# A change to a kernel

A Trainium2 kernel in raw Bass. Each change is traced through the code before it is run; then its result is given, and at the end why.

## The inputs

The reference program's inputs, by name, type and shape:

~~~text
x: float32 [1250, 512]
src: int32 [40000]
dst: int32 [40000]
edge_type_4: int32 [40000]
L0_gnn_self_W: float32 [512, 512]
L0_gnn_self_b: float32 [512]
L0_gnn_rel_W: float32 [4, 512, 512]
L0_gnn_rel_b: float32 [4, 512]
L0_gnn_ln1_w: float32 [512]
L0_gnn_ln1_b: float32 [512]
L0_gnn_W1: float32 [512, 1024]
L0_gnn_b1: float32 [1024]
L0_gnn_W2: float32 [1024, 512]
L0_gnn_b2: float32 [512]
L0_gnn_ln2_w: float32 [512]
L0_gnn_ln2_b: float32 [512]
L0_mix_Wq: float32 [512, 512]
L0_mix_bq: float32 [512]
L0_mix_Wk: float32 [512, 512]
L0_mix_bk: float32 [512]
L0_mix_Wv: float32 [512, 512]
L0_mix_bv: float32 [512]
L0_mix_Wp: float32 [512, 512]
L0_mix_bp: float32 [512]
L0_ffn_w_gate: float32 [1408, 512]
L0_ffn_w_up: float32 [1408, 512]
L0_ffn_w_down: float32 [512, 1408]
~~~

## The kernel

This version passes the check below. Parts that the changes do not touch are left out, as marked.

~~~python
from contextlib import ExitStack
import numpy as np
import concourse.bass as bass
from concourse import mybir
F32, F32R, F16, I32 = mybir.dt.float32, mybir.dt.float32r, mybir.dt.float16, mybir.dt.int32
ALU, ACT, AX = mybir.AluOpType, mybir.ActivationFunctionType, mybir.AxisListType
EPS = 1e-5
N, D, E, R, HEADS = 1250, 512, 40000, 4, 8
P = 128
T, NT = 10, 125
C = D // P
DH = D // HEADS
FF1, FFN = 2 * D, 1408
K1, KF = FF1 // P, FFN // P
GROUPS_PER_TILE, GW = 4, 32
G = T * GROUPS_PER_TILE
ETILES = (E + P - 1) // P
EB = (ETILES + P - 1) // P
ROUND, HALF = 10, 5
KEY = 2048
NO_DST = 4095.0
XSCALE = 1024.0
CH = [(0, 418), (418, 834), (834, 1250)]
CHW = 418
def program(nc, a, out):
    x, src, dst, typ = a["x"], a["src"], a["dst"], a["edge_type_4"]
    xg = nc.dram_tensor("xn_parts", (N, 2 * D), F16).ap()
    top = ExitStack()
    with top:
        def sem(name):
            return top.enter_context(nc.semaphore(name))
        def tensors(stack):
            return lambda name, shape, dt=F32: stack.enter_context(nc.sbuf_tensor(name, shape, dt))
        bank = [top.enter_context(nc.psum_tensor(f"bank{i}", [P, 512], F32)) for i in range(8)]
        sb = tensors(top)
        ident = sb("ident", [P, P])
        epsc = sb("epsc", [P, 1])
        bmask = sb("bmask", [P, P])
        st = ExitStack()
        sb = tensors(st)
        ctxbd = sb("ctxbd", [P, 4, P])
        ksumbd = sb("ksumbd", [P, 4, P])
        st.close()
        sb = tensors(top)
        wrawP = [sb(f"wrawP{s}", [P, C * P]) for s in range(2)]
        pair = sb("pair", [P, 2, P])
        b1c = sb("b1c", [P, K1])
        lnst = sb("lnst", [NT, T, 6])
        lnst4 = sb("lnst4", [NT, T, C, 6])
        lnmv = sb("lnmv", [NT, T, 2])
        lnsd = sb("lnsd", [NT, T])
        lnrs = sb("lnrs", [NT, T])
        lnsh = sb("lnsh", [NT, T])
        st = ExitStack()
        sb = tensors(st)
        wrawA = [sb(f"wrawA{s}", [P, K1 * P]) for s in range(2)]
        tmpA = [sb(f"tmpA{s}", [P, CHW]) for s in range(2)]
        at = sb("at", [P, CHW])
        b2 = sb("b2", [NT, D])
        st.close()
        sb = tensors(top)
        yx = sb("yx", [NT, T, D])
        qs = sb("qs", [P, 5, KF])
        low = ExitStack()
        sb = tensors(low)
        xn = sb("xn", [NT, T, D])
        qT = sb("qT", [P, C, N])
        st = ExitStack()
        sb = tensors(st)
# ... lines 70 to 88 left out
        sb = tensors(st)
        ST = sb("ST", [P, C, R, P])
# ... lines 91 to 116 left out
        A = sb("A", [P, 4, GW])
# ... lines 118 to 131 left out
        sb = tensors(st)
# ... lines 133 to 135 left out
        sb = tensors(up)
# ... lines 137 to 142 left out
        sb = tensors(st)
        bcast2 = {n: sb("c_" + n, [NT, D]) for n in ("ln2_w", "ln2_b", "bp")}
# ... lines 145 to 147 left out
        sb = tensors(st)
# ... lines 149 to 151 left out
        sb = tensors(up)
# ... lines 153 to 163 left out
        sb = tensors(st)
# ... lines 165 to 171 left out
        N_CONSTS = 9
        QSTEPS = 8
        N_BOUND = 5 + 4 * EB
        s = {}
        def S(name):
            if name not in s:
                s[name] = sem(name)
            return s[name]
        xg_stored = [S("xg_stored0"), S("xg_stored1")]
        gathered = [S(f"gathered{k}") for k in range(ROUND)]
        PER_TILE = dict(
# ... lines 183 to 187 left out
        def cur(name, i, k=1):
            return PER_TILE[name] * (i + 1) + k
        def prev(name, i):
            return PER_TILE[name] * (i + 1)
        def start_credit(eng, names):
            for n in names:
                eng.sem_inc(S(n), PER_TILE[n])
        def transposes(dst_bank, src_of, n, rows, cols, width):
            for c in range(n):
                last = nc.tensor.transpose(dst_bank[0:cols, c * width:c * width + rows], src_of(c), ident[0:rows, 0:rows])
            return last
        def bview(b, n, w):
            return b[:, 0:n * w].rearrange("p (c w) -> p c w", c=n)
        TS, QK, SPS, AGG, CTX = bank[1], (bank[2], bank[3]), bank[4], bank[5], (bank[6], bank[7])
        TP = bank[0]
        SUMT = (TS, bank[3], TS, TS)
        CNT = bank[0][:, 504:505]
        DEG = bank[0][0:NT, 506:508]
        MARK = bank[0][:, 508:509]
        CREDIT = 4
        PASS_COUNTS = dict(loaded=0) | {k: CREDIT for k in ("whi", "wlo", "mm", "wT", "quant", "outT", "backT", "backed", "used")}
        class Pass:
            def __init__(self, name, U, K, src, raw, h, l, act, mode, q=None, outT=None):
                self.name, self.U, self.K, self.src, self.raw, self.h, self.l = name, U, K, src, raw, h, l
                self.act, self.mode, self.q, self.outT = act, mode, q, outT
# ... lines 213 to 224 left out
            def s(self, what, slot):
                return S(f"{self.name}_loaded{slot}" if what == "loaded" else f"pass_{what}{slot}")
            def cur(self, what, u, k=None):
                m = self.per[what]
                return u * m + (self.base[what] + (m if k is None else k))
            def prev(self, what, u):
                return u * self.per[what] + self.base[what]
        w1_src = lambda u, sl: a["L0_gnn_W1"].rearrange("(c p) f -> p c f", p=P)[:, :, bass.ds((2 * u + sl) * P, P)]
        w2_src = lambda u, sl: a["L0_gnn_W2"].rearrange("(c p) f -> p c f", p=P)[:, :, bass.ds((2 * u + sl) * P, P)]
        wp_src = lambda u, sl: a["L0_mix_Wp"][bass.ds((2 * u + sl) * P, P), :]
        gu_src = lambda u, sl: a[("L0_ffn_w_gate", "L0_ffn_w_up")[sl]][bass.ds(u * P, P), :]
        wd_src = lambda u, sl: a["L0_ffn_w_down"][bass.ds((2 * u + sl) * P, P), :]
        W1 = Pass("w1", 4, C, w1_src, wrawA, whA, wlA, (x1h, x1l), "gelu")
        W2 = Pass("w2", 2, K1, w2_src, wrawA, whA, wlA, (gh, gl), "w2", outT=outTA)
        WP = Pass("wp", 2, C, wp_src, wrawP, whA, wlA, (x1h, x1l), "mix", outT=outTA)
        GU = Pass("gu", KF, C, gu_src, wrawF, whF, wlF, (nh, nl), "gateup", q=wqF)
        WD = Pass("wd", 2, KF, wd_src, wrawD, whD, wlD, (hh, hl), "down", q=wqD, outT=outTD)
        TB = (bank[6], bank[7])
        XB = bank[3:6]
        MB = ((bank[0], bank[1], bank[2]), (bank[3], bank[4], bank[5]))
        PLO_W1 = 2 + 3 * 2 * W1.U
        LN2_HALF = T // 2
        ATTN_AT = [(0, 1), (1, 0), (1, 2)]
        def quant_at(p, u, sl, k):
            tiles_before = 2 * (p.base["quant"] - CREDIT)
            return u * (2 * QSTEPS) + ((tiles_before + sl + 1) * QSTEPS + k)
        def f32(v):
            return v.bitcast(F32)
        def pass_credit(eng, whats):
            for w in whats:
                for sl in range(2):
                    eng.sem_inc(S(f"pass_{w}{sl}"), CREDIT)
        CHAIN = [(p, u, sl) for p in (W2, WP) for u in range(p.U) for sl in range(2)]
        DOWN = [(WD, u, sl) for u in range(WD.U) for sl in range(2)]
        BACK = [(0, 4), (4, 8), (8, 10)]
        def tb_of(p, sl, ci):
            return (sl * len(p.chunks) + ci) % 2
        block = top.enter_context(nc.Block())
        @block.sync
        def _(sp):
            xv = x.rearrange("(t p) f -> p t f", p=NT)
            sp.dma_start(xn[0:112, :, :], xv[0:112, :, :]).then_inc(S("x_loaded"), 16)
            sp.dma_start(xn[112:NT, :, :], xv[112:NT, :, :]).then_inc(S("x_loaded"), 16)
            sp.wait_ge(S("epad"), 1)
            full = (EB - 1) * P
# ... lines 270 to 285 left out
            sp.dma_start(selfW[:, :, :], a["L0_gnn_self_W"].rearrange("(c p) f -> p c f", p=P)).then_inc(S("selfW_loaded"), 16)
            sp.dma_start(b1c[:, :], a["L0_gnn_b1"].rearrange("(c p) -> p c", p=P), allow_slow_non_contiguous=True).then_inc(S("biases_loaded"), 16)
            sp.wait_ge(S("wT_ps"), 3 * C)
            sp.wait_ge(S("bound_int"), 1)
# ... lines 290 to 294 left out
            def load(p, u, sl):
                sp.wait_ge(p.s(p.raw_free, sl), p.prev(p.raw_free, u))
                dst_ap = p.raw[sl][:, 0:p.K * P]
                if not p.transposed:
                    dst_ap = dst_ap.rearrange("p (k f) -> p k f", k=p.K)
                sp.dma_start(dst_ap, p.src(u, sl)).then_inc(p.s("loaded", sl), 16)
            def load_pass(p):
                with sp.Fori(0, p.U) as u:
                    for sl in range(2):
                        load(p, u, sl)
            def row(v):
                return a[v].rearrange("(o f) -> o f", o=1).broadcast_to([NT, D])
            sp.dma_start(b2[:, :], row("L0_gnn_b2")).then_inc(S("b2_loaded"), 16)
            load_pass(W1)
            load_pass(W2)
            sp.wait_ge(S("pair_ready"), W1.U)
            load_pass(WP)
            for sl in range(2):
                sp.wait_ge(W2.s("wlo", sl), W2.cur("wlo", W2.U - 1))
            sp.dma_start(yx[0:112, :, :], xv[0:112, :, :]).then_inc(S("x_again"), 16)
            sp.dma_start(yx[112:NT, :, :], xv[112:NT, :, :]).then_inc(S("x_again"), 16)
            for sl in range(2):
                sp.wait_ge(W2.s("mm", sl), W2.cur("mm", W2.U - 1))
            for n in bcast2:
                sp.dma_start(bcast2[n][:, :], row("L0_mix_bp" if n == "bp" else "L0_gnn_" + n)).then_inc(S("bias2_loaded"), 16)
            load_pass(GU)
            load(WD, 0, 0)
            for sl in range(2):
                sp.wait_ge(GU.s("mm", sl), GU.cur("mm", GU.U - 1))
            load(WD, 0, 1)
            for u in range(1, WD.U):
# ... lines 326 to 328 left out
            for o in range(2 * WD.U):
                sp.wait_ge(WD.s("backed", o % 2), WD.cur("backed", o // 2))
                sp.dma_start(ov[0:112, :, o * P:(o + 1) * P], yx[0:112, :, o * P:(o + 1) * P]).then_inc(S("out_stored"), 16)
                sp.dma_start(ov[112:NT, :, o * P:(o + 1) * P], yx[112:NT, :, o * P:(o + 1) * P]).then_inc(S("out_stored"), 16)
            sp.wait_ge(S("out_stored"), 16 * 4 * WD.U)
        @block.gpsimd
        def _(pool):
# ... lines 336 to 338 left out
            nc.gpsimd.memset(bmask[:, :], 0.0).then_inc(S("consts_mem"), 1)
            pool.wait_ge(S("consts_mem"), 2)
            nc.gpsimd.affine_select(out=ident[:, :], in_=ident[:, :], compare_op=ALU.not_equal, fill=1.0, base=0,
                                    pattern=[[-1, P]], channel_multiplier=1).then_inc(S("consts_iota"), 1)
# ... lines 343 to 346 left out
            nc.gpsimd.iota(gmi[:, :, :], pattern=[[-1, 4], [0, GW]], base=0, channel_multiplier=1).then_inc(S("consts_iota"), 1)
            pool.wait_ge(S("bound_int"), 1)
            pool.wait_ge(S("edge_out"), 2)
            for k in range(2):
                pool.wait_ge(xg_stored[k], 16 * T // 2)
            n = pool.alloc_register("gather_round")
            pool.reg_mov(n, 0)
            with pool.Fori(0, G) as g:
                lo = pool.value_load(bounds[0:1, bass.ds(g, 1)], min_val=0, max_val=ETILES)
                hi = pool.value_load(bounds[0:1, bass.ds(g + (G + 1), 1)], min_val=0, max_val=ETILES)
                with pool.Fori(lo, hi, ROUND) as tb:
                    m = pool.snap(n, min_val=0, max_val=G * 33)
                    for h in range(2):
                        pool.wait_ge(S("slots_used"), m * ROUND + HALF * (h + 1))
                        nc.gpsimd.tensor_copy(idx[:, h, :], srcT[:, bass.ds(tb + HALF * h, HALF)]).then_inc(S("idx_ready"), 1)
                        pool.wait_ge(S("idx_ready"), m * 2 + (h + 1))
                        pool.sem_inc(S("pool_passed"), 1)
                        for k in range(HALF):
                            slot = HALF * h + k
                            nc.gpsimd.indirect_dma_start(
                                out=ring[:, slot, :], out_offset=None, in_=xg[:, :],
                                in_offset=bass.IndirectOffsetOnAxis(ap=idx[:, h, k:k + 1], axis=0)).then_inc(gathered[slot], 16)
                    pool.reg_add(n, n, 1)
            G_ = nc.gpsimd
            pool.wait_ge(S("b2_loaded"), 16)
            pool.wait_ge(S("x1c_ps"), T)
            for t in range(T):
                G_.tensor_tensor(xn[:, t, :], xn[:, t, :], b2[:, :], ALU.add).then_inc(S("b2_added"), 1)
            with pool.Fori(0, W1.U) as u:
                for sl in range(2):
                    for ch, (n0, n1) in enumerate(CH):
                        g = (bass.ds(2 * u + sl, 1), slice(n0, n1))
                        pool.wait_ge(S("phi"), 6 * u + (3 * sl + ch + 1))
                        G_.tensor_tensor(gl[:, g[0], g[1]].rearrange("p o n -> p (o n)"), tmpA[(3 * sl + ch) % 2][:, 0:n1 - n0],
                                         f32(gh[:, g[0], g[1]]).rearrange("p o n -> p (o n)"), ALU.subtract).then_inc(S("plo"), 1)
            for pr in range(C):
                pool.wait_ge(S("attn_hi"), pr + 1)
                G_.tensor_tensor(x1l[:, pr, :], qT[:, pr, :], f32(x1h[:, pr, :]), ALU.subtract).then_inc(S("attn_lo"), 1)
            pool.wait_ge(S("bias2_loaded"), 48)
            G_.tensor_tensor(bcast2["bp"][:, :], bcast2["bp"][:, :], bcast2["ln2_b"][:, :], ALU.add).then_inc(S("bias_sum"), 1)
            pool.wait_ge(S("bias_sum"), 1)
            def quantised(p, u, sl):
                pool.wait_ge(S("quant_step"), quant_at(p, u, sl, QSTEPS))
                w, wq = p.raw[sl][:, 0:p.K * P], p.q[sl][:, 0:p.K * P]
                G_.tensor_tensor(wq, wq, w, ALU.add).then_inc(p.s("quant", sl), 1)
            def ln2_affine(t0, t1_):
                for t in range(t0, t1_):
                    pool.wait_ge(S("ln2_rows"), t + 1)
                    G_.tensor_tensor(xn[:, t, :], xn[:, t, :], bcast2["ln2_w"][:, :], ALU.mult).then_inc(S("ln2_scaled"), 1)
                    pool.wait_ge(S("ln2_scaled"), t + 1)
                    G_.tensor_tensor(xn[:, t, :], xn[:, t, :], bcast2["bp"][:, :], ALU.add).then_inc(S("ln2_ready"), 1)
            ln2_affine(0, LN2_HALF)
            quantised(GU, 0, 0)
            ln2_affine(LN2_HALF, T)
            quantised(GU, 0, 1)
            def gateup(u, last):
                if not last:
                    quantised(GU, u + 1, 0)
                    quantised(GU, u + 1, 1)
                else:
                    quantised(WD, 0, 0)
                for ch, (n0, n1) in enumerate(CH):
                    pool.wait_ge(S("sil"), 3 * u + (ch + 1))
                    G_.tensor_tensor(hl[:, bass.ds(u, 1), n0:n1].rearrange("p o n -> p (o n)"), sg[ch][:, 0:n1 - n0],
                                     f32(hh[:, bass.ds(u, 1), n0:n1]).rearrange("p o n -> p (o n)"), ALU.subtract).then_inc(S("plo"), 1)
            with pool.Fori(0, GU.U - 1) as u:
                gateup(u, False)
            gateup(GU.U - 1, True)
            quantised(WD, 0, 1)
# ... lines 416 to 419 left out
        def _(act):
            start_credit(act, ["xs_ready", "xT_ready", "q_exp", "k_exp", "qT_saved", "S_saved", "ST_saved", "sd_ready"])
            pass_credit(act, ["whi", "outT", "used"])
            act.wait_ge(S("ln0_stats"), T + 1)
            nc.scalar.activation(lnsd[:, :], lnmv[:, :, 1], ACT.Sqrt, bias=epsc[0:NT, 0:1]).then_inc(S("ln0_sd"), 1)
            def save_w(n, c):
                act.wait_ge(S("wT_ps"), n * C + c + 1)
                nc.scalar.copy(wqkv[:, c, n, :], bank[(n * C + c) % 4][:, :]).then_inc(S("wT_saved"), 1)
# ... lines 428 to 430 left out
            for t in range(T):
                act.wait_ge(S("xn_rows"), t + 1)
                if t >= 2:
                    act.wait_ge(xg_stored[t % 2], 16 * (t // 2))
                nc.scalar.activation(xgst[:, t % 2, 0:D], xn[:, t, :], ACT.Identity, scale=XSCALE).then_inc(S("xhi_ready"), 1)
            for c in range(C):
                save_w(2, c)
            def copy_rows(t):
                nc.scalar.copy(xs[:, :], xn[:, bass.ds(t, 1), :].rearrange("p o f -> p (o f)")).then_inc(S("xs_ready"), 1)
            def tail_sd(i):
                act.wait_ge(S("var_ready"), cur("var_ready", i))
                nc.scalar.activation(sd[:, :], mv[:, 1:2], ACT.Sqrt, bias=epsc[0:NT, 0:1]).then_inc(S("sd_ready"), 1)
            def tile(i, first):
                def save_S(j):
                    act.wait_ge(S("group_done"), cur("group_done", i, j + 1))
                    if j == 0:
                        act.wait_ge(S("cnt_ready"), prev("cnt_ready", i))
                    nc.scalar.copy(cntb[:, j:j + 1], CNT).then_inc(S("S_saved"), 1)
                    nc.scalar.activation(S_sb[:, j % 2, :], SPS[:, :], ACT.Copy, scale=1.0 / XSCALE).then_inc(S("S_saved"), 1)
                def save_ST(j):
                    act.wait_ge(S("ST_ps"), cur("ST_ps", i, j + 1))
                    nc.scalar.copy(ST[:, :, :, GW * j:GW * (j + 1)],
                                   SUMT[j][:, :].rearrange("p (c t d) -> p c t d", c=C, t=R)).then_inc(S("ST_saved"), 1)
                save_S(0)
                save_S(1)
                act.wait_ge(S("xnT_ps"), cur("xnT_ps", i))
                act.wait_ge(S("self_ps"), prev("self_ps", i))
                nc.scalar.copy(xT[:, :, :], bview(TP, C, NT)).then_inc(S("xT_ready"), 1)
                if not first:
# ... lines 460 to 483 left out
            def weights_hi(p, u, sl):
                for ci, (k0, k1) in enumerate(p.chunks):
                    if p.transposed:
                        act.wait_ge(p.s("wT", sl), p.cur("wT", u, ci + 1))
                        source = TB[tb_of(p, sl, ci)][:, 0:(k1 - k0) * P]
                    else:
                        act.wait_ge(p.s("loaded", sl), p.cur("loaded", u))
                        source = p.raw[sl][:, 0:p.K * P]
                    if ci == 0:
                        act.wait_ge(p.s("mm", sl), p.prev("mm", u))
                    nc.scalar.copy(p.h[sl][:, k0 * P:k1 * P], source).then_inc(p.s("whi", sl), 1)
            def results(p, u, sl):
                for ch, (n0, n1) in enumerate(CH):
                    w = n1 - n0
                    if p.mode == "gelu":
                        act.wait_ge(p.s("mm", sl), p.cur("mm", u, ch + 1))
                        b = (3 * sl + ch) % 2
                        act.wait_ge(S("plo"), 6 * u + 3 * sl + ch + 1 )
                        act.sem_inc(S("act_passed"), 1)
                        nc.scalar.activation(tmpA[b][:, 0:w], MB[sl][ch][:, 0:w], ACT.Gelu,
                                             bias=b1c[:, bass.ds(2 * u + sl, 1)]).then_inc(p.s("used", sl), 1)
                        act.wait_ge(p.s("used", sl), p.cur("used", u, ch + 1))
                        nc.scalar.copy(gh[:, bass.ds(2 * u + sl, 1), n0:n1].rearrange("p o n -> p (o n)"), tmpA[b][:, 0:w]).then_inc(S("phi"), 1)
                    elif p.mode == "gateup":
                        if sl == 0:
                            act.wait_ge(p.s("mm", 0), p.cur("mm", u, ch + 1))
                            act.wait_ge(S("plo"), 3 * u + (PLO_W1 - 2 + ch))
                            nc.scalar.activation(sg[ch][:, 0:w], MB[0][ch][:, 0:w], ACT.Silu).then_inc(p.s("used", 0), 1)
                        else:
                            act.wait_ge(p.s("used", 1), p.cur("used", u, ch + 1))
                            nc.scalar.copy(hh[:, bass.ds(u, 1), n0:n1].rearrange("p o n -> p (o n)"), sg[ch][:, 0:w]).then_inc(S("sil"), 1)
                    else:
                        act.wait_ge(p.s("mm", sl), p.cur("mm", u, ch + 1))
                        if ch == 0:
                            if sl == 0:
                                act.wait_ge(p.s("backT", 1), p.prev("backT", u))
                            else:
                                act.wait_ge(p.s("backT", 0), p.cur("backT", u))
                        nc.scalar.copy(p.outT[:, n0:n1], MB[sl][ch][:, 0:w]).then_inc(p.s("outT", sl), 1)
            def no_work(p, u, sl):
                pass
            def run(p, following, behind=None):
                def body(u, last):
                    weights_hi(p, u, 1)
                    results(p, u, 0)
                    weights_hi(*(following if last else (p, u + 1, 0)))
                    results(p, u, 1)
                    if behind and not last:
                        behind(u + 1)
                with act.Fori(0, p.U - 1) as u:
                    body(u, False)
                body(p.U - 1, True)
            def chain(tiles, following=None, beside=no_work):
                for tile_, nxt in zip(tiles, tiles[1:] + [following]):
                    if nxt:
                        weights_hi(*nxt)
                    if tile_[0] is W2:
                        beside(*tile_)
                    results(*tile_)
                    if tile_[0] is WP:
                        beside(*tile_)
            def pair_operands(u):
                act.wait_ge(S("attn_ps"), 3 * u + 3)
                nc.scalar.copy(pair[:, 0, :], ksumbd[:, bass.ds(u, 1), :].rearrange("p o f -> p (o f)"))
                nc.scalar.copy(pair[:, 1, :], ctxbd[:, bass.ds(u, 1), :].rearrange("p o f -> p (o f)")).then_inc(S("pair_ready"), 1)
            def attention_hi(u, sl):
                if (u, sl) == (0, 0):
                    act.wait_ge(S("attn_full"), 3 * C + 1)
                    for k in range(2):
                        act.wait_ge(W1.s("mm", k), W1.cur("mm", W1.U - 1))
                nc.scalar.copy(x1h[:, 2 * u + sl, :], qT[:, 2 * u + sl, :]).then_inc(S("attn_hi"), 1)
            def ln2_rows(u, sl):
                if (u, sl) == (0, 0):
                    act.wait_ge(S("ln2_stats"), T)
                    nc.scalar.activation(lnsd[:, :], lnmv[:, :, 1], ACT.Sqrt, bias=epsc[0:NT, 0:1]).then_inc(S("ln2_sd"), 1)
                if u == 0:
                    act.wait_ge(S("ln2_shift"), 1)
                    for t in range(LN2_HALF * sl, LN2_HALF * (sl + 1)):
                        nc.scalar.activation(xn[:, t, :], xn[:, t, :], ACT.Identity, bias=lnsh[:, t:t + 1],
                                             scale=lnrs[:, t:t + 1]).then_inc(S("ln2_rows"), 1)
            def beside_chain(p, u, sl):
                (attention_hi if p is W2 else ln2_rows)(u, sl)
            pair_operands(0)
            weights_hi(W1, 0, 0)
            for t in range(T):
                act.wait_ge(S("x1c_ps"), t + 1)
                nc.scalar.copy(x1h[:, :, t * NT:(t + 1) * NT], bview(XB[t % 3], C, NT)).then_inc(S("x1c_hi"), 1)
            act.wait_ge(S("biases_loaded"), 16 * 11)
            run(W1, (W2, 0, 0), pair_operands)
            chain(CHAIN, (GU, 0, 0), beside_chain)
            act.wait_ge(S("ln3_stats"), T)
            nc.scalar.activation(lnsd[:, :], lnmv[:, :, 1], ACT.Sqrt, bias=epsc[0:NT, 0:1]).then_inc(S("ln3_sd"), 1)
            for t in range(T):
                act.wait_ge(S("n3c_ps"), t + 1)
                nc.scalar.copy(nh[:, :, t * NT:(t + 1) * NT], bview(XB[t % 3], C, NT)).then_inc(S("n3c_hi"), 1)
            run(GU, (WD, 0, 0))
            chain(DOWN)
        @block.tensor
        def _(pe):
            pe.sem_inc(S("attn_ps"), 3)
            start_credit(pe, ["xnT_ps", "q_ps", "k_ps", "v_ps", "self_ps", "qT_ps", "ctx_done", "group_done", "ST_ps", "rel_done"])
            pe.sem_inc(S("slots_used"), ROUND)
            pass_credit(pe, ["mm", "wT", "backT"])
            pe.wait_ge(S("consts_iota"), 1)
            def weights_T(n):
                pe.wait_ge(S(f"w{'qkv'[n]}_loaded"), 16)
                for c in range(C):
                    k = n * C + c
                    if k >= 4:
                        pe.wait_ge(S("wT_saved"), k - 3)
                    transposes(bank[k % 4], lambda b: wstage[:, n, b, c * P:(c + 1) * P], C, P, P, P).then_inc(S("wT_ps"), 1)
# ... lines 595 to 613 left out
            def relations(i, r0, r1):
                for r in range(r0, r1):
                    for c in range(C):
                        nc.tensor.matmul(AGG[0:NT, :], ST[:, c, r, 0:NT], relW[:, r * C + c, :], start=r + c == 0, stop=False)
            def relation_biases(i):
                pe.wait_ge(S("A_ready"), cur("A_ready", i))
                av = A[:, :, :].rearrange("p g d -> p (g d)")[:, 0:NT]
                nc.tensor.matmul(AGG[0:NT, :], av, relb[:, :], start=False, stop=True)
                nc.tensor.matmul(DEG, av, ones[:, :], start=True, stop=True, skip_group_check=True).then_inc(S("rel_done"), 1)
            def tile(i, first):
                def neighbours(j):
# ... lines 625 to 628 left out
                    if j == 0:
                        pe.wait_ge(S("qT_saved"), prev("qT_saved", i))
                    if j == 2:
                        pe.wait_ge(S("xT_ready"), cur("xT_ready", i))
# ... lines 633 to 649 left out
                def sums_T(j):
                    pe.wait_ge(S("S_saved"), 2 * (i * 4 + j) + 10)
                    transposes(SUMT[j], lambda c: S_sb[:, j % 2, c * P:(c + 1) * P], C, P, P, P).then_inc(S("ST_ps"), 1)
                def project(b, w, name):
                    for c in range(C):
                        last = nc.tensor.matmul(b[0:NT, :], xT[:, c, :], w(c), start=c == 0, stop=c == C - 1)
                    last.then_inc(S(name), 1)
# ... lines 657 to 704 left out
            def to_columns(name, ready, ch):
                t0 = 0 if ch == 0 else -(-CH[ch - 1][1] // NT)
                t1_ = -(-CH[ch][1] // NT)
                for t in range(t0, t1_):
                    ready(t)
                    if t >= 3:
                        pe.wait_ge(S(name + "_hi"), t - 2)
                        pe.wait_ge(S(name + "_lo"), t - 2)
                    transposes(XB[t % 3], lambda c: xn[:, t, c * P:(c + 1) * P], C, NT, P, NT).then_inc(S(name + "_ps"), 1)
                for part in ("_hi", "_lo"):
                    pe.wait_ge(S(name + part), t1_)
# ... lines 716 to 737 left out
            def attention(u, ch):
                n0, n1 = CH[ch]
                if ch == 0:
                    pe.wait_ge(S("pair_ready"), u + 1)
                pe.wait_ge(S("attn_nd"), 3 * u + (ch + 1))
                q = qT[:, bass.ds(u, 1), n0:n1].rearrange("p o n -> p (o n)")
                nc.tensor.matmul(TB[0][:, 0:n1 - n0], pair[:, 0, :], q, start=True, stop=True)
                nc.tensor.matmul(TB[1][:, 0:n1 - n0], pair[:, 1, :], q, start=True, stop=True).then_inc(S("attn_ps"), 1)
            def nothing(*_):
                pass
# ... lines 748 to 787 left out
            def run(p, following, before):
                def weights_at(*tile_):
                    return dict(after=lambda ch: weights_T2(*tile_, 0) if ch == 1 else None,
                                amid=lambda ch: weights_T2(*tile_, 1) if ch == 2 else None)
                def body(u, last, before=nothing):
                    products(p, u, 0, before, **weights_at(p, u, 1))
                    products(p, u, 1, **weights_at(*(following if last else (p, u + 1, 0))))
                body(0, False, before)
                with pe.Fori(1, p.U - 1) as u:
                    body(u, False)
                body(p.U - 1, True)
            def chain(tiles, before, following=None):
                for i, tile_ in enumerate(tiles):
                    last_tile = tiles[i - 1] if i else None
                    nxt = tiles[i + 1] if i + 1 < len(tiles) else following
                    def amid(ch):
                        if ch == 1 and last_tile:
                            back(*last_tile, 1, tile_)
                        if ch == 2 and nxt:
                            weights_T2(*nxt, 1, last_tile)
                    def after(ch):
                        if ch == 0 and last_tile:
                            back(*last_tile, 0, tile_)
                        if ch == 1 and nxt:
                            weights_T2(*nxt, 0, last_tile)
                    products(*tile_, before[tile_[0]] if tile_[1:] == (0, 0) else nothing, amid, after)
                for part in range(2):
                    back(*tiles[-1], part, following)
            def before_w1(ch):
                to_columns("x1c", x1_tile_ready, ch)
                if ch == 1:
                    pe.wait_ge(S("ctx_bd_ready"), 1)
            def x1_tile_ready(t):
                pe.wait_ge(S("x1_ready"), cur("x1_ready", t))
                if t == 2:
                    pe.wait_ge(S("y_ready"), cur("y_ready", T - 1))
            def before_w2(ch):
                pe.wait_ge(S("phi"), 3 * 2 * W1.U - 2 + ch)
                pe.wait_ge(S("plo"), PLO_W1 - 2 + ch)
            def before_wp(ch):
                if ch == 0:
                    pe.wait_ge(S("attn_hi"), C)
                    pe.wait_ge(S("attn_lo"), C)
            def before_gu(ch):
                to_columns("n3c", lambda t: pe.wait_ge(S("n3_rows"), t + 1), ch)
            def before_wd(ch):
                missing = 2 if ch == 0 else 0
                pe.wait_ge(S("sil"), 3 * GU.U - missing)
                pe.wait_ge(S("plo"), PLO_W1 + 3 * GU.U - missing)
# ... lines 837 to 844 left out
        def _(dve):
            V = nc.vector
# ... lines 847 to 857 left out
            def const(ins):
                ins.then_inc(S("consts_vec"), 1)
# ... lines 860 to 887 left out
            def bound(ins, wait=True):
                bv[0] += 1
                ins.then_inc(S("bound_val"), 1)
                if wait:
                    dve.wait_ge(S("bound_val"), bv[0])
# ... lines 893 to 946 left out
            def heads(v):
                return v[:, :].rearrange("p (h e) -> p h e", h=HEADS)
            def over(v):
                return v[:, :].rearrange("p (h o) -> p h o", o=1).broadcast_to([NT, HEADS, DH])
            def tail(i):
# ... lines 952 to 962 left out
                dve.wait_ge(S("sd_ready"), cur("sd_ready", i))
                V.reciprocal(rs[:, :], sd[:, :]).then_inc(S("tail_step"), 1)
                dve.wait_ge(S("tail_step"), cur("tail_step", i, 5))
                V.tensor_scalar(y1[:, :], y1[:, :], mv[:, 0:1], rs[:, 0:1], ALU.subtract, ALU.mult).then_inc(S("tail_step"), 1)
                dve.wait_ge(S("tail_step"), cur("tail_step", i, 6))
                V.tensor_tensor(y1[:, :], y1[:, :], bcast["ln1_w"][:, :], ALU.mult).then_inc(S("tail_step"), 1)
                dve.wait_ge(S("tail_step"), cur("tail_step", i, 7))
                V.tensor_tensor(xn[:, bass.ds(i, 1), :].rearrange("p o f -> p (o f)"), y1[:, :], bcast["ln1_b"][:, :],
                                ALU.add).then_inc(S("x1_ready"), 1)
            def tile(i, first):
                def shifted(b, name, z, mx, k):
                    dve.wait_ge(S(name + "_ps"), cur(name + "_ps", i))
                    V.tensor_tensor(z[:, :], b[0:NT, :], bcast["b" + name][:, :], ALU.add).then_inc(S(name + "_biased"), 1)
                    dve.wait_ge(S(name + "_biased"), cur(name + "_biased", i))
                    V.reduce_max(mx[:, :], heads(z), AX.X).then_inc(S("soft_step"), 1)
                    dve.wait_ge(S("soft_step"), cur("soft_step", i, k))
                    V.tensor_tensor(heads(z), heads(z), over(mx), ALU.subtract).then_inc(S(name + "_shift"), 1)
                def normed(name, z, sm, k):
                    dve.wait_ge(S(name + "_exp"), cur(name + "_exp", i))
                    V.reduce_sum(sm[:, :], heads(z), AX.X).then_inc(S("soft_step"), 1)
                    dve.wait_ge(S("soft_step"), cur("soft_step", i, k))
                    V.reciprocal(sm[:, :], sm[:, :]).then_inc(S("soft_step"), 1)
                    dve.wait_ge(S("soft_step"), cur("soft_step", i, k + 1))
                    V.tensor_tensor(heads(z), heads(z), over(sm), ALU.mult).then_inc(S(name + "_soft"), 1)
                onehots(i * 4 + 1)
                onehots(i * 4 + 2)
                if not first:
                    tail(i - 1)
                onehots(i * 4 + 3)
                dve.wait_ge(S("qT_ps"), prev("qT_ps", i))
                shifted(QK[0], "q", qf, mxq, 1)
                dve.wait_ge(S("ctx_done"), prev("ctx_done", i))
                shifted(QK[1], "k", kf, mxk, 2)
                normed("q", qf, smq, 3)
# ... lines 997 to 999 left out
                V.tensor_tensor(vf[:, :, 0:P], QK[0][0:NT, :].rearrange("p (a b) -> p a b", a=4),
                                bcast["bv"][:, :].rearrange("p (a b) -> p a b", a=4), ALU.add).then_inc(S("v_biased"), 1)
                dve.wait_ge(S("self_ps"), cur("self_ps", i))
                V.tensor_tensor(t1[:, :], QK[1][0:NT, :], bcast["self_b"][:, :], ALU.add).then_inc(S("self_added"), 1)
                dve.wait_ge(S("self_added"), cur("self_added", i))
                V.tensor_tensor(t1[:, :], t1[:, :], xn[:, bass.ds(i, 1), :].rearrange("p o f -> p (o f)"), ALU.add).then_inc(S("tail_step"), 1)
                dve.wait_ge(S("S_saved"), cur("S_saved", i, 8))
                V.transpose(cntT[:, :], cntb[:, :]).then_inc(S("cnt_ready"), 1)
                dve.wait_ge(S("cnt_ready"), cur("cnt_ready", i))
                V.tensor_tensor(A[:, :, :], gmask[:, :, :], cntT[:, :].rearrange("p (o d) -> p o d", o=1).broadcast_to([P, 4, GW]),
                                ALU.mult).then_inc(S("A_ready"), 1)
            tile(0, True)
            with dve.Fori(1, T) as i:
# ... lines 1013 to 1020 left out
            def columns_lo(name, hi, lo, t):
                dve.wait_ge(S(name + "_hi"), t + 1)
                nodes = slice(t * NT, (t + 1) * NT)
                V.tensor_tensor(lo[:, :, nodes], bview(XB[t % 3], C, NT), f32(hi[:, :, nodes]), ALU.subtract).then_inc(S(name + "_lo"), 1)
            def weights_lo(p, u, sl):
                for ci, (k0, k1) in enumerate(p.chunks):
                    dve.wait_ge(p.s("whi", sl), p.cur("whi", u, ci + 1))
                    source = TB[tb_of(p, sl, ci)][:, 0:(k1 - k0) * P] if p.transposed else p.raw[sl][:, 0:p.K * P]
                    V.tensor_tensor(p.l[sl][:, k0 * P:k1 * P], source, f32(p.h[sl][:, k0 * P:k1 * P]), ALU.subtract).then_inc(p.s("wlo", sl), 1)
            def quantise(p, u, sl):
                step = S("quant_step")
                at_step = lambda k: quant_at(p, u, sl, k)
                w, wq, K = p.raw[sl], p.q[sl], p.K
                groups = [(k, slice(k * P, (k + 1) * P)) for k in range(K)]
                dve.wait_ge(p.s("loaded", sl), p.cur("loaded", u))
                dve.wait_ge(p.s("wT", sl), p.prev("wT", u))
                dve.wait_ge(step, at_step(0))
                V.tensor_reduce(qs[:, 0, 0:K], w[:, 0:K * P].rearrange("p (k f) -> p k f", k=K), AX.X, ALU.add,
                                apply_absolute_value=True).then_inc(step, 1)
                dve.wait_ge(step, at_step(1))
                V.tensor_scalar(qs[:, 1, 0:K], qs[:, 0, 0:K], 1.0 / P, EPS, ALU.mult, ALU.add).then_inc(step, 1)
                dve.wait_ge(step, at_step(2))
                for n, m in enumerate((0.5, -0.5, -1.0)):
                    V.tensor_scalar(qs[:, 2 + n, 0:K], qs[:, 1, 0:K], m, None, ALU.mult).then_inc(step, 1)
                dve.wait_ge(step, at_step(5))
                for k, g in groups:
                    last = V.tensor_scalar(wq[:, g], w[:, g], qs[:, 2, k:k + 1], None, ALU.is_gt)
                last.then_inc(step, 1)
                dve.wait_ge(step, at_step(6))
                for k, g in groups:
                    last = V.scalar_tensor_tensor(wq[:, g], w[:, g], qs[:, 3, k:k + 1], wq[:, g], ALU.is_lt, ALU.subtract)
                last.then_inc(step, 1)
                dve.wait_ge(step, at_step(7))
                for k, g in groups:
                    last = V.scalar_tensor_tensor(wq[:, g], wq[:, g], qs[:, 4, k:k + 1], w[:, g], ALU.mult, ALU.subtract)
                last.then_inc(step, 1)
            def attention(u, ch):
                n0, n1 = CH[ch]
                w = n1 - n0
                dve.wait_ge(S("attn_ps"), 3 * u + (3 + ch + 1))
                dve.wait_ge(S("attn_full"), 3 * u + (ch + 1))
                V.reciprocal(at[:, 0:w], TB[0][:, 0:w]).then_inc(S("attn_rd"), 1)
                dve.wait_ge(S("attn_rd"), 3 * u + (ch + 1))
                V.tensor_tensor(at[:, 0:w], TB[1][:, 0:w], at[:, 0:w], ALU.mult).then_inc(S("attn_nd"), 1)
                dve.wait_ge(S("attn_nd"), 3 * u + (ch + 2))
                q = qT[:, bass.ds(u, 1), n0:n1].rearrange("p o n -> p (o n)")
                V.tensor_tensor(q, q, at[:, 0:n1 - n0], ALU.add).then_inc(S("attn_full"), 1)
            def results(p, u, sl):
                if p.mode == "gelu":
                    for ch in ((0,), (1, 2))[sl]:
                        attention(u, ch)
                elif p.mode == "gateup":
                    if sl == 0:
                        return
                    for ch, (n0, n1) in enumerate(CH):
                        w = n1 - n0
                        dve.wait_ge(p.s("used", 0), p.cur("used", u, ch + 1))
                        dve.wait_ge(p.s("mm", 1), p.cur("mm", u, ch + 1))
                        V.tensor_tensor(sg[ch][:, 0:w], MB[1][ch][:, 0:w], sg[ch][:, 0:w], ALU.mult).then_inc(p.s("used", 1), 1)
                else:
                    rows = xn if p.mode == "w2" else yx
                    for q, (t0, t1_) in enumerate(BACK):
                        dve.wait_ge(p.s("backT", sl), p.cur("backT", u, q + 1))
                        r = rows[:, t0:t1_, bass.ds((2 * u + sl) * P, P)]
                        V.tensor_tensor(r, r, TB[q % 2][0:NT, 0:(t1_ - t0) * P].rearrange("p (t f) -> p t f", f=P),
                                        ALU.add).then_inc(p.s("backed", sl), 1)
            def no_work(p, u, sl):
                pass
            def run(p, following):
                def body(u, last):
                    if p.q:
                        quantise(*(following if last else (p, u + 1, 0)))
                    weights_lo(p, u, 1)
                    results(p, u, 0)
                    if p.q and not last:
                        quantise(p, u + 1, 1)
                    weights_lo(*(following if last else (p, u + 1, 0)))
                    results(p, u, 1)
                with dve.Fori(0, p.U - 1) as u:
                    body(u, False)
                body(p.U - 1, True)
            def chain(tiles, following=None, ahead=no_work, beside=no_work):
                for tile_, nxt in zip(tiles, tiles[1:] + [following]):
                    if nxt:
                        weights_lo(*nxt)
                    ahead(*tile_)
                    results(*tile_)
                    beside(*tile_)
            lc = [0]
            def step(ins, wait=False):
                lc[0] += 1
                ins.then_inc(S("ln2_step"), 1)
                if wait:
                    dve.wait_ge(S("ln2_step"), lc[0])
            def add_ln2(t0, t1_):
                for t in range(t0, t1_):
                    dve.wait_ge(S("ln2_ready"), t + 1)
                    V.tensor_tensor(yx[:, t, :], yx[:, t, :], xn[:, t, :], ALU.add).then_inc(S("ln2_done"), 1)
            def chunk_stats(p, u, sl, rows):
                c = 2 * u + sl
                dve.wait_ge(p.s("backed", sl), p.cur("backed", u))
                for t in range(T):
                    step(V.bn_stats(lnst4[:, t, c, :], rows[:, t, c * P:(c + 1) * P]), c == C - 1 and t == T - 1)
            def aggregate(name):
                for t in range(T):
                    V.bn_aggr(lnmv[:, t, :], lnst4[:, t, :, :]).then_inc(S(name), 1)
            def beside_wp(u, sl):
                if (u, sl) == (0, 0):
                    dve.wait_ge(S("ln2_sd"), 1)
                    step(V.reciprocal(lnrs[:, :], lnsd[:, :]), True)
                    V.scalar_tensor_tensor(lnsh[:, :], lnmv[:, :, 0], -1.0, lnrs[:, :], ALU.mult, ALU.mult).then_inc(S("ln2_shift"), 1)
                    quantise(GU, 0, 0)
                elif (u, sl) == (0, 1):
                    quantise(GU, 0, 1)
                elif (u, sl) == (1, 0):
                    for k in range(2):
                        dve.wait_ge(WP.s("backed", k), WP.cur("backed", 1 - k))
                    add_ln2(0, T)
                    dve.wait_ge(S("ln2_done"), T)
                    for c in range(C - 1):
                        chunk_stats(WP, c // 2, c % 2, yx)
                else:
                    chunk_stats(WP, u, sl, yx)
            def beside_chain(p, u, sl):
                if p is WP:
                    beside_wp(u, sl)
                    return
                chunk_stats(W2, u, sl, xn)
                if (u, sl) == (W2.U - 1, 1):
                    aggregate("ln2_stats")
                    dve.wait_ge(S("x_again"), 32)
            dve.wait_ge(S("x1_ready"), cur("x1_ready", T - 1))
            weights_lo(W1, 0, 0)
            for t in range(T):
                columns_lo("x1c", x1h, x1l, t)
            run(W1, (W2, 0, 0))
            dve.wait_ge(S("b2_added"), T)
            chain(CHAIN, (GU, 0, 0), beside=beside_chain)
            aggregate("ln3_stats")
            dve.wait_ge(S("ln3_sd"), 1)
            step(V.reciprocal(lnrs[:, :], lnsd[:, :]), True)
            def n3_rows(t):
                V.tensor_scalar(xn[:, t, :], yx[:, t, :], lnmv[:, t, 0:1], lnrs[:, t:t + 1],
                                ALU.subtract, ALU.mult).then_inc(S("n3_rows"), 1)
            for t in range(3):
                n3_rows(t)
            for t in range(T):
                if t + 3 < T:
                    n3_rows(t + 3)
                columns_lo("n3c", nh, nl, t)
            run(GU, (WD, 0, 0))
            for sl in range(2):
                dve.wait_ge(GU.s("mm", sl), GU.cur("mm", GU.U - 1))
            quantise(WD, 0, 1)
            chain(DOWN, ahead=lambda p, u, sl: quantise(p, u + 1, sl) if u + 1 < p.U else None)
INPUTS = ("x", "src", "dst", "edge_type_4", "L0_gnn_self_W", "L0_gnn_self_b", "L0_gnn_rel_W", "L0_gnn_rel_b", "L0_gnn_ln1_w",
# ... lines 1177 to 1179 left out
def kernel(**inputs):
# ... lines 1181 to 1184 left out
    for name in INPUTS:
        v = np.ascontiguousarray(inputs[name])
        arrays[name] = v
        aps[name] = nc.dram_tensor(name, v.shape, mybir.dt.from_np(v.dtype), kind="ExternalInput").ap()
    out = nc.dram_tensor("out", (N, D), F32, kind="ExternalOutput").ap()
# ... lines 1190 to 1193 left out
~~~

## The check

Each version is built for the chip and then run in the instruction-level simulator with its race detector on. The run must end, and the outputs must be finite and agree with the reference within bounds. A version can fail by a data race, a semaphore race, a deadlock, NaN or inf, wrong values, a read of memory that it has not written, or a refusal by the build. The simulator fills memory that was never written with NaN and refuses most reads of bytes that still belong to an earlier tile.

## Change 1, to the kernel above

~~~diff
--- before.py
+++ after.py
@@ -50,7 +50,6 @@
         lnmv = sb("lnmv", [NT, T, 2])
         lnsd = sb("lnsd", [NT, T])
         lnrs = sb("lnrs", [NT, T])
-        lnsh = sb("lnsh", [NT, T])
         st = ExitStack()
         sb = tensors(st)
         wrawA = [sb(f"wrawA{s}", [P, K1 * P]) for s in range(2)]
@@ -243,7 +242,6 @@
         XB = bank[3:6]
         MB = ((bank[0], bank[1], bank[2]), (bank[3], bank[4], bank[5]))
         PLO_W1 = 2 + 3 * 2 * W1.U
-        LN2_HALF = T // 2
         ATTN_AT = [(0, 1), (1, 0), (1, 2)]
         def quant_at(p, u, sl, k):
             tiles_before = 2 * (p.base["quant"] - CREDIT)
@@ -368,10 +366,6 @@
                                 in_offset=bass.IndirectOffsetOnAxis(ap=idx[:, h, k:k + 1], axis=0)).then_inc(gathered[slot], 16)
                     pool.reg_add(n, n, 1)
             G_ = nc.gpsimd
-            pool.wait_ge(S("b2_loaded"), 16)
-            pool.wait_ge(S("x1c_ps"), T)
-            for t in range(T):
-                G_.tensor_tensor(xn[:, t, :], xn[:, t, :], b2[:, :], ALU.add).then_inc(S("b2_added"), 1)
             with pool.Fori(0, W1.U) as u:
                 for sl in range(2):
                     for ch, (n0, n1) in enumerate(CH):
@@ -379,6 +373,10 @@
                         pool.wait_ge(S("phi"), 6 * u + (3 * sl + ch + 1))
                         G_.tensor_tensor(gl[:, g[0], g[1]].rearrange("p o n -> p (o n)"), tmpA[(3 * sl + ch) % 2][:, 0:n1 - n0],
                                          f32(gh[:, g[0], g[1]]).rearrange("p o n -> p (o n)"), ALU.subtract).then_inc(S("plo"), 1)
+            pool.wait_ge(S("b2_loaded"), 16)
+            pool.wait_ge(S("x1c_ps"), T)
+            for t in range(T):
+                G_.tensor_tensor(xn[:, t, :], xn[:, t, :], b2[:, :], ALU.add).then_inc(S("b2_added"), 1)
             for pr in range(C):
                 pool.wait_ge(S("attn_hi"), pr + 1)
                 G_.tensor_tensor(x1l[:, pr, :], qT[:, pr, :], f32(x1h[:, pr, :]), ALU.subtract).then_inc(S("attn_lo"), 1)
@@ -389,15 +387,10 @@
                 pool.wait_ge(S("quant_step"), quant_at(p, u, sl, QSTEPS))
                 w, wq = p.raw[sl][:, 0:p.K * P], p.q[sl][:, 0:p.K * P]
                 G_.tensor_tensor(wq, wq, w, ALU.add).then_inc(p.s("quant", sl), 1)
-            def ln2_affine(t0, t1_):
-                for t in range(t0, t1_):
-                    pool.wait_ge(S("ln2_rows"), t + 1)
-                    G_.tensor_tensor(xn[:, t, :], xn[:, t, :], bcast2["ln2_w"][:, :], ALU.mult).then_inc(S("ln2_scaled"), 1)
-                    pool.wait_ge(S("ln2_scaled"), t + 1)
-                    G_.tensor_tensor(xn[:, t, :], xn[:, t, :], bcast2["bp"][:, :], ALU.add).then_inc(S("ln2_ready"), 1)
-            ln2_affine(0, LN2_HALF)
+            for t in range(T):
+                pool.wait_ge(S("ln2_scaled"), t + 1)
+                G_.tensor_tensor(xn[:, t, :], xn[:, t, :], bcast2["bp"][:, :], ALU.add).then_inc(S("ln2_ready"), 1)
             quantised(GU, 0, 0)
-            ln2_affine(LN2_HALF, T)
             quantised(GU, 0, 1)
             def gateup(u, last):
                 if not last:
@@ -533,15 +526,13 @@
                 with act.Fori(0, p.U - 1) as u:
                     body(u, False)
                 body(p.U - 1, True)
-            def chain(tiles, following=None, beside=no_work):
+            def chain(tiles, following=None, ahead=no_work, beside=no_work):
                 for tile_, nxt in zip(tiles, tiles[1:] + [following]):
                     if nxt:
                         weights_hi(*nxt)
-                    if tile_[0] is W2:
-                        beside(*tile_)
+                    ahead(*tile_)
                     results(*tile_)
-                    if tile_[0] is WP:
-                        beside(*tile_)
+                    beside(*tile_)
             def pair_operands(u):
                 act.wait_ge(S("attn_ps"), 3 * u + 3)
                 nc.scalar.copy(pair[:, 0, :], ksumbd[:, bass.ds(u, 1), :].rearrange("p o f -> p (o f)"))
@@ -552,17 +543,17 @@
                     for k in range(2):
                         act.wait_ge(W1.s("mm", k), W1.cur("mm", W1.U - 1))
                 nc.scalar.copy(x1h[:, 2 * u + sl, :], qT[:, 2 * u + sl, :]).then_inc(S("attn_hi"), 1)
-            def ln2_rows(u, sl):
-                if (u, sl) == (0, 0):
+            def ahead_chain(p, u, sl):
+                if p is W2:
+                    attention_hi(u, sl)
+                elif (u, sl) == (0, 0):
                     act.wait_ge(S("ln2_stats"), T)
                     nc.scalar.activation(lnsd[:, :], lnmv[:, :, 1], ACT.Sqrt, bias=epsc[0:NT, 0:1]).then_inc(S("ln2_sd"), 1)
-                if u == 0:
-                    act.wait_ge(S("ln2_shift"), 1)
-                    for t in range(LN2_HALF * sl, LN2_HALF * (sl + 1)):
-                        nc.scalar.activation(xn[:, t, :], xn[:, t, :], ACT.Identity, bias=lnsh[:, t:t + 1],
-                                             scale=lnrs[:, t:t + 1]).then_inc(S("ln2_rows"), 1)
             def beside_chain(p, u, sl):
-                (attention_hi if p is W2 else ln2_rows)(u, sl)
+                if p is WP and (u, sl) == (0, 0):
+                    act.wait_ge(S("ln2_rs"), 1)
+                    for t in range(T):
+                        nc.scalar.activation(xn[:, t, :], xn[:, t, :], ACT.Copy, scale=lnrs[:, t:t + 1]).then_inc(S("ln2_scaled"), 1)
             pair_operands(0)
             weights_hi(W1, 0, 0)
             for t in range(T):
@@ -570,7 +561,7 @@
                 nc.scalar.copy(x1h[:, :, t * NT:(t + 1) * NT], bview(XB[t % 3], C, NT)).then_inc(S("x1c_hi"), 1)
             act.wait_ge(S("biases_loaded"), 16 * 11)
             run(W1, (W2, 0, 0), pair_operands)
-            chain(CHAIN, (GU, 0, 0), beside_chain)
+            chain(CHAIN, (GU, 0, 0), ahead_chain, beside_chain)
             act.wait_ge(S("ln3_stats"), T)
             nc.scalar.activation(lnsd[:, :], lnmv[:, :, 1], ACT.Sqrt, bias=epsc[0:NT, 0:1]).then_inc(S("ln3_sd"), 1)
             for t in range(T):
@@ -1033,7 +1024,8 @@
                 w, wq, K = p.raw[sl], p.q[sl], p.K
                 groups = [(k, slice(k * P, (k + 1) * P)) for k in range(K)]
                 dve.wait_ge(p.s("loaded", sl), p.cur("loaded", u))
-                dve.wait_ge(p.s("wT", sl), p.prev("wT", u))
+                if not (isinstance(u, int) and u == 0):
+                    dve.wait_ge(p.s("wT", sl), p.prev("wT", u))
                 dve.wait_ge(step, at_step(0))
                 V.tensor_reduce(qs[:, 0, 0:K], w[:, 0:K * P].rearrange("p (k f) -> p k f", k=K), AX.X, ALU.add,
                                 apply_absolute_value=True).then_inc(step, 1)
@@ -1124,38 +1116,42 @@
             def aggregate(name):
                 for t in range(T):
                     V.bn_aggr(lnmv[:, t, :], lnst4[:, t, :, :]).then_inc(S(name), 1)
-            def beside_wp(u, sl):
-                if (u, sl) == (0, 0):
+            def ahead_chain(p, u, sl):
+                if p is WP and (u, sl) == (0, 0):
+                    dve.wait_ge(S("bias2_loaded"), 48)
+                    dve.wait_ge(S("ln2_stats"), T)
+                    for t in range(T):
+                        V.scalar_tensor_tensor(xn[:, t, :], xn[:, t, :], lnmv[:, t, 0:1], bcast2["ln2_w"][:, :],
+                                               ALU.subtract, ALU.mult).then_inc(S("ln2_weighted"), 1)
                     dve.wait_ge(S("ln2_sd"), 1)
-                    step(V.reciprocal(lnrs[:, :], lnsd[:, :]), True)
-                    V.scalar_tensor_tensor(lnsh[:, :], lnmv[:, :, 0], -1.0, lnrs[:, :], ALU.mult, ALU.mult).then_inc(S("ln2_shift"), 1)
+                    dve.wait_ge(S("ln2_weighted"), T)
+                    V.reciprocal(lnrs[:, :], lnsd[:, :]).then_inc(S("ln2_rs"), 1)
+                    dve.wait_ge(S("x_again"), 32)
+            def beside_chain(p, u, sl):
+                if p is W2:
+                    chunk_stats(W2, u, sl, xn)
+                    if (u, sl) == (W2.U - 1, 1):
+                        aggregate("ln2_stats")
+                elif (u, sl) == (0, 0):
                     quantise(GU, 0, 0)
+                    quantise(GU, 0, 1)
                 elif (u, sl) == (0, 1):
-                    quantise(GU, 0, 1)
-                elif (u, sl) == (1, 0):
                     for k in range(2):
-                        dve.wait_ge(WP.s("backed", k), WP.cur("backed", 1 - k))
+                        dve.wait_ge(WP.s("backed", k), WP.cur("backed", 0))
                     add_ln2(0, T)
                     dve.wait_ge(S("ln2_done"), T)
+                elif (u, sl) == (1, 0):
                     for c in range(C - 1):
                         chunk_stats(WP, c // 2, c % 2, yx)
                 else:
                     chunk_stats(WP, u, sl, yx)
-            def beside_chain(p, u, sl):
-                if p is WP:
-                    beside_wp(u, sl)
-                    return
-                chunk_stats(W2, u, sl, xn)
-                if (u, sl) == (W2.U - 1, 1):
-                    aggregate("ln2_stats")
-                    dve.wait_ge(S("x_again"), 32)
             dve.wait_ge(S("x1_ready"), cur("x1_ready", T - 1))
             weights_lo(W1, 0, 0)
             for t in range(T):
                 columns_lo("x1c", x1h, x1l, t)
             run(W1, (W2, 0, 0))
             dve.wait_ge(S("b2_added"), T)
-            chain(CHAIN, (GU, 0, 0), beside=beside_chain)
+            chain(CHAIN, (GU, 0, 0), ahead_chain, beside_chain)
             aggregate("ln3_stats")
             dve.wait_ge(S("ln3_sd"), 1)
             step(V.reciprocal(lnrs[:, :], lnsd[:, :]), True)
~~~

### Trace

1. Hunks in diff order:
- `lnsh` is dropped, 40 bytes per partition; `LN2_HALF` is dropped.
- Pool: the `b2` add into `xn` (`b2_added`) moves behind the W1 `gl` loop. `ln2_affine` becomes one `bp` add per t behind `ln2_scaled`.
- ACT: `chain` gains `ahead`. `ahead_chain` holds the attention copies and the sqrt. `beside_chain` scales `xn` by `lnrs` after WP(0,0), behind `ln2_rs`.
- DVE `quantise`: the `wT` wait is skipped for integer u == 0.
- DVE: `ahead_chain` writes (xn-mean)*ln2_w (`ln2_weighted`), then `lnrs`, then waits `x_again`. Both GU(0,*) quantises follow WP(0,0), `add_ln2` follows WP(0,1), and three chunk stats follow WP(1,0).

2. `b2` placement. The stack with `wrawA`, `tmpA`, `at` and `b2` is closed before `yx` is allocated. Its bytes are 8192 + 3344 + 1672 + 2048 = 15256, and `yx` takes 10*512*4 = 20480, so `yx` covers `b2`. Could the reload of x into `yx` overtake the later read of `b2`? Sync waits `W2.cur("wlo", 1)` on both slots. Of the W2 tiles, DVE issues only `weights_lo(W2,0,0)` before `dve.wait_ge(S("b2_added"), T)`; (1,0) and (1,1) come after it. The final `wlo` values therefore imply all 10 `b2` reads have completed.

3. Does the later `b2_added` close a cycle? Pool now needs 24 `phi` first. The last ones need ACT `results(W1,3,1)`, which needs `mm` and, ahead of it in ACT order, `weights_hi(W2,0,0)`. On DVE, `weights_lo(W1,3,1)`, all attention chunks and `weights_lo(W2,0,0)` precede the `b2_added` wait. ACT's `plo` wait for item 23 is plo >= 24, that is 22 finished items with the two credits, and pool reaches those without DVE work past the wait. No edge of that chain needs DVE past the wait. The PE lines in `products` and `weights_T2` are left out.

4. DVE waits on `bias2_loaded` in front of `results(WP,0,0)`. Sync reaches those loads only after `load(WP,1,1)`, the W2 `wlo` waits, and the W2 `mm` waits. Is WP(0,1) already transposed? In `chain`, `weights_lo(*nxt)` with nxt = WP(0,1) comes before `ahead`, and it needs `whi`, which needs that slot's source. So whether `raw_free` is `wT` or `wlo`, the release of slot 1 is behind DVE already. W2 `mm` is final because `results(W2,1,1)` was consumed. Three DMAs give 48, the full value, so no partial completion can meet the wait.

5. ACT and DVE around WP(0,0). DVE has issued `aggregate("ln2_stats")` before `weights_lo(WP,0,1)`. ACT does `weights_hi(WP,0,1)`, waits `ln2_stats` = 10, takes the sqrt, then `results(WP,0,0)`, then waits `ln2_rs`. DVE waits `ln2_sd`, which ACT supplies before its results. Each side's wait is served by earlier work on the other.

6. Same-engine visibility. The Trainium skill's VectorE page warns that back-to-back DVE operations do not make a read-after-write safe. Here `lnmv` is read after `ln2_stats` T; the last `bn_stats` step waits for the whole `ln2_step` count before `bn_aggr`; `xn` results were waited by `backed`. The reciprocal comes after `ln2_weighted` T, so `ln2_rs` covers the ten `xn` writes for ACT. ACT's scaling signals per t, pool waits t+1 and adds `bp`, and `bias_sum` covers `bp` itself.

7. Operands. The stt has tensors [125,512] in SBUF, starting at the same partition, and a [125,1] fp32 scalar: legal. ACT `Copy` takes scale as a [125,1] pointer; the ScalarE page allows immediate or per-partition scale. Algebra: (x-mean)*w*rs + ln2_b + bp equals the old value. `ln2_w` is written by DMA and only read afterwards. Its new reader precedes `ln2_rs`, `ln2_scaled` and `ln2_ready`, so later reuse ordered by `ln2_ready` remains ordered.

8. The skipped `wT` wait. Which calls have integer u == 0? GU(0,0), GU(0,1), WD(0,0), WD(0,1). Inside `dve.Fori` the argument is a loop value plus 1, so reuse of `wqF` from GU(1) on keeps its wait, and WD(1,*) has u = 1. For WD(0,0), DVE had already run `weights_lo(GU,10,0)`, behind that slot's transposes. WD(0,1) follows both GU `mm` waits. For GU(0,*), no earlier pass has a `wqF`; the dropped value counted WP transposes of `wrawP`, a different buffer in the top stack.

9. Would the removal expose memory that shares bytes with `wqF`? Its allocation line is left out. The old slot-0 wait stopped at the transpose of WP(1,0), while `x1h`, `whA` and `outTA` remain in use through WP(1,1), so that wait could not have protected them. `qT` readers finish before `attn_lo`/`attn_hi` reach C, which PE awaits before WP products, and DVE has consumed WP(0,0) results. Nothing printed relies on the removed edge.

10. Both quantises before `weights_lo(WP,1,0)`: GU slot 1 must be loaded now. If GU's `raw_free` were `wT`, loading slot 1 would need the WP(1,1) transpose, which needs DVE beyond this point, a cycle. The `raw_free` definition is left out. `w` is last read by pool's `G_.tensor_tensor(wq, wq, w, ALU.add)`, which signals `quant`, and `quant` has a CREDIT base. With that release, GU(0,*) need only credit. Steps: each quantise gives 1+1+3+1+1+1 = 8; slot 0 runs 8 to 16, slot 1 starts at 16, ends at 24. Pool waits 16 and 24.

11. `add_ln2` after WP(0,1): it waits `backed` for u = 0 on both slots, exactly the results issued so far. `ln2_ready` needs ACT's scaling after WP(0,0) and pool's adds, neither needing later DVE work. After `ln2_done` T, chunks 2 and 3 are accumulated into `yx`. Stats for c = 0,1,2 run after WP(1,0), and c = 3 after WP(1,1), each behind its `backed` value, so sums are complete.

12. Later overwrites. ln3's `lnsd` sqrt follows ACT's own `ln2_rs` wait; the ln3 `lnrs` reciprocal follows `ln3_sd`, hence ACT's scaling. `ln2_rows` and `ln2_shift` have no printed user left; two names go and two come.

13. Weighing: no printed line yields a race, wrong value or cycle. The riskiest new access is DVE's early read of `ln2_w` and rewrite of `xn`, closed by `bias2_loaded` 48 and by `ln2_weighted` T ahead of `ln2_rs`. The residual risk is a deadlock through GU's unseen `raw_free`, or an unseen overlap of `wqF`. The forecast is a pass.

Verdict before the run: it passes the check (chance of passing: 83 in 100).

### Result

The version passed the check.

## Why change 1 passed

A near version failed with a data race:

~~~text
RaceCondition: Single-core race (core 0)
READ(lnmv) without proper synchronization with prior op WRITE(lnmv) which is DVE instruction #587, but this READ is only synchronized with DVE instructions through #586.
Prior Instruction I-5352 : DVE BNStatsAggregate wait:S[ln2_step]>=40 out=[dt.float32@lnmv_set:[[20, 125], [1, 2]]] in=[dt.float32@lnst4_set:[[240, 125], [1, 24]]]  update:S[ln2_stats]++1
[cut]
~~~

From that version to this one:

~~~diff
--- before.py
+++ after.py
@@ -1025,5 +1025,6 @@
                 groups = [(k, slice(k * P, (k + 1) * P)) for k in range(K)]
                 dve.wait_ge(p.s("loaded", sl), p.cur("loaded", u))
-                dve.wait_ge(p.s("wT", sl), p.prev("wT", u))
+                if not (isinstance(u, int) and u == 0):
+                    dve.wait_ge(p.s("wT", sl), p.prev("wT", u))
                 dve.wait_ge(step, at_step(0))
                 V.tensor_reduce(qs[:, 0, 0:K], w[:, 0:K * P].rearrange("p (k f) -> p k f", k=K), AX.X, ALU.add,
@@ -1119,4 +1120,5 @@
                 if p is WP and (u, sl) == (0, 0):
                     dve.wait_ge(S("bias2_loaded"), 48)
+                    dve.wait_ge(S("ln2_stats"), T)
                     for t in range(T):
                         V.scalar_tensor_tensor(xn[:, t, :], xn[:, t, :], lnmv[:, t, 0:1], bcast2["ln2_w"][:, :],
~~~

The easiest place to break is the new early read of `lnmv`. DVE writes it with `V.bn_aggr(lnmv[:, t, :], ...)` and now reads `lnmv[:, t, 0:1]` before any `ln2_sd` wait. In the kernel before the change, DVE's `lnsh` computation read `lnmv` after `dve.wait_ge(S("ln2_sd"), 1)`, which ACT signals only behind `ln2_stats` at T.

The near version had only `bias2_loaded` 48 in front, which says nothing about the aggregates. The message names a READ of `lnmv` against DVE instruction #587, a `BNStatsAggregate` that updates `ln2_stats`, with synchronization only through #586. The reader is likely the new `scalar_tensor_tensor`. `dve.wait_ge(S("ln2_stats"), T)` closes it, because all ten aggregates must have completed. The rule comes from the message and from the VectorE page: same-engine program order does not make a read-after-write safe.

The other differing line drops the `wT` wait for integer `u == 0`. Slot 1 would likely have waited there for the WP(1,1) transposes. `quantise(GU, 0, 1)` now stands before `weights_lo` of WP(1,0), whose first products PE issues before those transposes, so a deadlock was likely. That version was not run alone, and the counts are left out.

On a chip. No chip run of this version is shown, and a pass in the simulator leaves that open.

The trace in hindsight. The forecast was right. Step 6 decided it: "`lnmv` is read after `ln2_stats` T" is the line whose absence gave the near version's race.

Steps 8 and 9 weighed the dropped `wT` wait only as lost protection, and step 9 counted slot 0 alone. Slot 1, where keeping the wait would likely deadlock, was not examined. Steps 4, 8, 9 and 10 rest partly on left-out lines: `raw_free`, the base counts and the place of `wqF`. Step 10 guesses `quant` as the release. The pass settles for the simulator that no cycle through GU's slot 1 load and no reported overlap of `wqF` exists; it does not show which release is used.

To carry over. When a read on VectorE moves ahead of a cross-engine wait that implied its producer, itself on VectorE, was complete, check that another wait that covers the producer, or an explicit drain, replaces it, as the wait on `ln2_stats` at its full count does here. When a `quantise` call moves earlier in the chain, check each wait inside it, per slot, against work the same engine now issues later.
